# A change to a kernel

A Trainium2 kernel in raw Bass. Each change is traced through the code before it is run; then its result is given, and at the end why.

## The inputs

The reference program's inputs, by name, type and shape:

~~~text
x: float32 [8, 128, 512]
ctx_4096: float32 [8, 128, 512]
mask_BxSxS2_bk0: bool [8, 128, 128]
L0_xattn_position_bias: float32 [32, 128, 128]
L0_xattn_ln_weight: float32 [512]
L0_xattn_w_q: float32 [4096, 512]
L0_xattn_w_k: float32 [4096, 512]
L0_xattn_w_v: float32 [4096, 512]
L0_xattn_w_out: float32 [512, 4096]
L0_ffn_weight: float32 [512, 512]
L0_ffn_bias: float32 [512]
L0_ffn_gate_w: float32 [8, 512]
L0_ffn_in_channel_scale: float32 [8, 512]
L0_ffn_out_channel_scale: float32 [8, 512]
~~~

## The kernel

This version passes the check below. Parts that the changes do not touch are left out, as marked.

~~~python
from contextlib import ExitStack
import concourse.bass as bass
from concourse import mybir
F32 = mybir.dt.float32
F32R = mybir.dt.float32r
BF16 = mybir.dt.bfloat16
ALU = mybir.AluOpType
ACT = mybir.ActivationFunctionType
AX = mybir.AxisListType
P = 128
B = 8
D = 512
DC = D // P
NH = 32
HALF = B // 2
HT = HALF * P
VG = D // P
NG = NH // VG
NPAIR = NH // 2
NVG = NG // 2
E = 8
EPS = 1e-5
STACK = 64
# ... lines 24 to 28 left out
SLOT = {1: 0, 6: 1, 2: 2, 5: 3, 7: 4, 4: 5, 3: 6}
PART = {1: 0, 6: 1, 2: 1, 5: 2, 7: 2, 4: 3, 3: 3}
PARTS = (slice(0, 1), slice(1, 3), slice(3, 5), slice(5, 7))
# ... lines 32 to 35 left out
VALUES = [("V", g, t) for g in range(NVG) for t in range(HALF)]
KEYS = [("K", p) for p in range(NPAIR)]
QUERIES = [("Q", p) for p in range(NPAIR)]
def groups():
    order = KEYS[0:2]
    for g in range(NVG):
        k = 2 + 3 * g
        order = order + VALUES[4 * g:4 * g + 2] + KEYS[k:k + 1] + VALUES[4 * g + 2:4 * g + 4] + KEYS[k + 1:k + 3]
    return order + KEYS[14:] + QUERIES
# ... lines 45 to 51 stand in the diff
    def put(cycle, slot, *found):
        beside.setdefault((cycle, slot), []).extend(found)
    def weights_at(m):
        return at[KEYS[m]] if m < NPAIR else at[QUERIES[m - NPAIR]]
    for m in range(NPAIR + 2):
        k = weights_at(m)
        near = m > 0 and weights_at(m - 1) == k - 1
        if m:
            put(k, 4 if near else 1, ("WX", m + 1, 0))
        put(k, 6 if near else 5, ("WX", m + 1, 1))
        put(k + 1, 1, ("WX", m + 1, 2))
        if m <= NPAIR:
            put(k + 1, 0, ("WL", m + 2, 0))
        put(k + 1, 2, ("WX", m + 1, 3))
        if m <= NPAIR:
            put(k + 1, 2, ("WL", m + 2, 1))
# ... lines 68 to 130 left out
    def product(n, i):
        return [("P", n, i), (READ[i], n)] + ([("SAVE", n, READ[i])] if n < NKV and READ[i] in RESULT else [])
    steps = [("WARM",), ("WS", 0), *[("WX", 0, part) for part in range(4)], ("WL", 1, 0), ("WL", 1, 1), ("VL", 0), ("WS", 1),
             ("CX", 1), ("CX", 2), *product(0, 1), ("CT", "T3"), ("CT", "T1"), ("CX", 7), ("WX", 1, 0), *product(0, 2),
             *product(1, 1), ("CT", "T2"), ("CX", 6), ("P", 0, 7), ("CX", 5), *product(0, 6), ("CT", "T4"), ("CX", 3), ("CX", 4),
             *product(0, 5), *product(0, 7)[1:]]
    for k in range(at[QUERIES[1]] + 1):
# ... lines 138 to 144 left out
        for slot in range(7):
            if slot in new:
                steps += product(k, new[slot])
            if slot in old:
                steps += product(k - 1, old[slot])
            steps += beside.get((k, slot), [])
    def slot(j, early, middle, late, extra=()):
# ... lines 152 to 200 stand in the diff
    group_at = {group: n for n, group in enumerate(GROUPS)}
    def count(*kinds):
        found = [step for step in steps if step[0] in kinds]
        assert len(set(found)) == len(found)
        return {step: n + 1 for n, step in enumerate(found)}
    nth_product = {step[1:]: n for step, n in count("P").items()}
    assert len(nth_product) == 7 * len(GROUPS)
    nth_act_read = count("E1", "C11")
    nth_dve_read = count("E6", "E65", "C22", "C12", "C21")
    nth_out = {step[1:]: n for step, n in count("OUT").items()}
    nth_split = {step[1:]: n for step, n in count("WX").items()}
# ... lines 212 to 216 left out
    unit_at = {unit: j for j, unit in enumerate(UNITS)}
    with ExitStack() as ctx:
# ... lines 219 to 227 left out
        w_stage = sb("w_stage", [P, 8, 2 * P], F32)
        w_hi, w_lo = sb("w_hi", [P, 7, 2 * P], F32R), sb("w_lo", [P, 7, 2 * P], F32R)
        ring = sb("ring", [P, 3, 4, 512], F32)
        mask_neg = sb("mask_neg", [P, B, P], BF16)
        bias_raw = sb("bias_raw", [P, 2, P], F32)
# ... lines 233 to 240 left out
        logit_neg_max = sb("logit_neg_max", [P, B], F32)
# ... lines 242 to 248 left out
        x_hi, x_lo = sb("x_hi", [P, 7, 2, 512], F32R), sb("x_lo", [P, 7, 2, 512], F32R)
        k_first, v_first = sb("k_first", [P, 2, B * P], F32), sb("v_first", [P, B, 2 * P], F32)
        probs, probs_t = sb("probs", [P, 2, HALF, P], F32), sb("probs_t", [P, 2, HALF * P], F32)
        k_second, v_second = sb("k_second", [P, 2, B * P], F32), sb("v_second", [P, B, 2 * P], F32)
        o_hi, o_lo = sb("o_hi", [P, 2, B * P], F32R), sb("o_lo", [P, 2, B * P], F32R)
        wo_raw = sb("wo_raw", [P, 2, D], F32)
        wo_hi, wo_lo = sb("wo_hi", [P, 2, D], F32R), sb("wo_lo", [P, 2, D], F32R)
        ffn_bias_bc = sb("ffn_bias_bc", [P, D], F32)
        scales_raw = sb("scales_raw", [STACK, 2, D], F32)
        routing = sb("routing", [P, B, STACK], F32)
        gate_sb, exps = sb("gate_sb", [P, DC, E], F32), sb("exps", [P, B, E], F32)
        gap = sb("gap", [P, 12 * 256 - 3 * D - B * STACK - DC * E - B * E], F32)
        bias_mask = sb("bias_mask", [P, 2, HALF, P], F32)
        acc = sb("acc", [P, B, D], F32)
        k_tiles, v_tiles = [k_first, k_second], [v_first, v_second]
# ... lines 264 to 266 left out
        mask_words = early[:, 6, 0:B * P // 4].bitcast(mybir.dt.uint32)
        mask_u8 = early[:, 6, 0:B * P // 4].bitcast(mybir.dt.uint8).rearrange("p (b k) -> p b k", k=P)
        scaled_hi = x_hi[:, 0:4].rearrange("p b c t -> p b (c t)")
        scaled_lo = x_lo[:, 0:4].rearrange("p b c t -> p b (c t)")
        sign_w = x_hi[:, 4:6].rearrange("p b c t -> p (b c) t")
# ... lines 272 to 288 stand in the diff
        d_x, d_lnw, d_mask = [sem(f"d_x{n}") for n in range(4)], sem("d_lnw"), sem("d_mask")
        d_acc = sem("d_acc")
        d_k, d_v = [sem("d_k0"), sem("d_k1")], [sem("d_v0"), sem("d_v1")]
        d_bias, d_wo = [sem("d_bias0"), sem("d_bias1")], sem("d_wo")
        d_ffn_w, d_ffn_small, d_out = sem("d_ffn_w"), sem("d_ffn_small"), sem("d_out")
        pe_warm, pe_prod, pe_x, pe_s, pe_t = [sem(n) for n in ("pe_warm", "pe_prod", "pe_x", "pe_s", "pe_t")]
        pe_pv, pe_out, pe_nt, pe_gate, pe_rt = [sem(n) for n in ("pe_pv", "pe_out", "pe_nt", "pe_gate", "pe_rt")]
# ... lines 296 to 298 left out
        a_wo_hi = sem("a_wo_hi")
        a_nt, a_rexp, a_rt, a_os, a_yhi = sem("a_nt"), sem("a_rexp"), sem("a_rt"), sem("a_os"), sem("a_yhi")
# ... lines 301 to 303 left out
        v_chain, v_var, v_ms, v_sign = sem("v_chain"), sem("v_var"), sem("v_ms"), sem("v_sign")
        v_fvar, v_n, v_rmax, v_routing = sem("v_fvar"), sem("v_n"), sem("v_rmax"), sem("v_routing")
        v_y, v_ylo, v_prod, v_stats = sem("v_y"), sem("v_ylo"), sem("v_prod"), sem("v_stats")
        v_scales, v_last_res = sem("v_scales"), sem("v_last_res")
        v_vsum, v_vs4, v_xsum, v_res, v_start = sem("v_vsum"), sem("v_vs4"), sem("v_xsum"), sem("v_res"), sem("v_start")
        g_zero, g_ident, g_bm, g_wsum, g_wlo = sem("g_zero"), sem("g_ident"), sem("g_bm"), sem("g_wsum"), sem("g_wlo")
        g_wo_lo, g_xb, g_res, g_clear = sem("g_wo_lo"), sem("g_xb"), sem("g_res"), sem("g_clear")
# ... lines 311 to 316 stand in the diff
                    parts[step[0]](*step[1:])
        def banks_of(n):
            if n >= NKV + 2:
                return proj_bank
            return (proj_bank, out_bank, s_bank)[(n - NKV) % 3]
# ... lines 322 to 325 left out
        def weights_of(n):
            kind, *index = GROUPS[n]
            return index[0] + (NPAIR if kind == "Q" else 0)
        def group_with(m):
            return group_at[("K", m) if m < NPAIR else ("Q", m - NPAIR)]
        def low_done(m, part):
            if m < ON_POOL:
                return v_wlo, nth_split[m, part]
            return g_wlo, nth_split[m, part] - 4 * ON_POOL
# ... lines 335 to 344 left out
        def last_score(p):
            return max(unit_at[2 * p + k, half] for k in range(2) for half in range(2)) + 1
# ... lines 347 to 354 left out
        def _(sp):
            def pair_weights(m, row):
                w = wk if m < NPAIR else wq
                h = 2 * (m % NPAIR)
                if m and row == 0:
                    sp.wait_ge(*low_done(m - 1, 0))
                    sp.wait_ge(*low_done(m - 1, 1))
                    sp.wait_ge(g_wsum, 4 * m)
                elif m:
                    sp.wait_ge(*low_done(m - 1, 2))
                    sp.wait_ge(*low_done(m - 1, 3))
# ... lines 366 to 380 left out
            def save(n, name):
# ... lines 382 to 387 left out
                else:
                    pair, b = 2 * (2 * index[0] + i), j * HALF + index[1]
# ... lines 390 to 393 left out
            def mask_load():
# ... lines 395 to 397 left out
                sp.dma_start(lnw_bc, ln_w.rearrange("(a n) -> a n", a=1).to_broadcast([P, D])).then_inc(d_lnw, 16)
            def x_load(i):
                if i >= HALF:
                    sp.wait_ge(v_hs, i - HALF + 1)
                sp.dma_start(x_tiles[:, i % HALF], x[i]).then_inc(d_x[i % HALF], 16)
            def keys_and_values(p):
                if p >= NPAIR:
                    return
                saved(group_at["K", p])
                for t in range(HALF):
# ... lines 408 to 411 left out
                elif p == 1:
                    sp.wait_ge(pe_prod, max(last_of(n) for n in range(NKV)))
                else:
                    sp.wait_ge(pe_s, last_score(p - 2))
                sp.dma_start(k_tiles[p % 2][:], k_spill[p]).then_inc(d_k[p % 2], 16)
# ... lines 417 to 426 stand in the diff
                else:
                    sp.wait_ge(g_wo_lo, p)
                sp.dma_start(wo_raw[:], wo[p]).then_inc(d_wo, 16)
            def residual_load():
                sp.wait_ge(pe_x, B)
                for tiles in halves:
                    sp.dma_start(acc[:, tiles], x[tiles].rearrange("b t n -> t b n")).then_inc(d_acc, 16)
            def small_loads():
                sp.wait_ge(g_clear, 1)
                sp.dma_start(ffn_bias_bc[:], ffn_bias.rearrange("(a n) -> a n", a=1).to_broadcast([P, D])).then_inc(d_ffn_small, 16)
# ... lines 437 to 447 stand in the diff
                else:
# ... lines 449 to 455 stand in the diff
            pool.memset(ident[:], 0.0).then_inc(g_zero, 1)
            pool.wait_ge(g_zero, 1)
            pool.affine_select(out=ident[:], in_=ident[:], compare_op=ALU.not_equal, fill=1.0, base=0,
                               pattern=[[-1, P]], channel_multiplier=1).then_inc(g_ident, 1)
            def pair_sums(m):
                for row in range(2):
                    pool.wait_ge(d_w[row], 16 * (m + 1))
                pool.tensor_tensor(w_stage[:, 4], w_stage[:, 0], w_stage[:, 5], ALU.subtract).then_inc(g_wsum, 1)
                pool.wait_ge(g_wsum, 4 * m + 1)
                pool.tensor_tensor(w_stage[:, 1], w_stage[:, 6], w_stage[:, 4], ALU.subtract).then_inc(g_wsum, 1)
                pool.tensor_tensor(w_stage[:, 3], w_stage[:, 5], w_stage[:, 6], ALU.add).then_inc(g_wsum, 1)
                pool.wait_ge(g_wsum, 4 * m + 2)
                pool.tensor_tensor(w_stage[:, 7], w_stage[:, 2], w_stage[:, 1], ALU.subtract).then_inc(g_wsum, 1)
            def query_weights_low(m, part):
                if m < ON_POOL:
                    return
                hi, lo = split_tiles(m, part)
# ... lines 473 to 490 stand in the diff
                pool.memset(routing[:], 0.0).then_inc(g_clear, 1)
            def ffn_bias_on(i):
                if i == 0:
                    pool.wait_ge(d_ffn_small, 80)
                pool.wait_ge(v_n, i + 1)
                pool.tensor_tensor(acc[:, i, :], acc[:, i, :], ffn_bias_bc[:], ALU.add).then_inc(g_xb, 1)
            def last_sum(i):
# ... lines 498 to 501 left out
                pool.tensor_tensor(acc[:, i, :], acc[:, i, :], res_tiles[:, i % 2, :], ALU.add).then_inc(g_res, 1)
            walk({"WS": pair_sums, "WX": query_weights_low, "BM": bias_and_mask, "WO": output_weights_low, "SMALL": clear,
                  "NT": ffn_bias_on, "M": last_sum})
        @block.scalar
        def _(act):
            def first_read(n):
                act.wait_ge(pe_prod, nth_product[n, 1])
                if n >= 3 and n - 3 < NKV:
                    act.wait_ge(d_save[n % 3], 64 * (n // 3))
                elif n >= 3:
                    act.wait_ge(pe_s, last_score(n - 3 - NKV))
                act.activation(ring[:, n % 3, 0], banks_of(n)[0][:], ACT.Copy).then_inc(a_read, 1)
            def c11(n):
                act.wait_ge(pe_prod, nth_product[n, 2])
                act.activation(ring[:, n % 3, RESULT["C11"]], banks_of(n)[0][:], ACT.Copy).then_inc(a_read, 1)
            def weights_high(m, part):
                hi, _ = split_tiles(m, part)
                if part == 0:
                    act.wait_ge(d_w[0], 16 * (m + 1))
                else:
                    act.wait_ge(g_wsum, 4 * m + {1: 2, 2: 3, 3: 4}[part])
# ... lines 523 to 525 left out
                if before >= 0:
                    for i in SLOT:
                        if PART[i] == part:
                            act.wait_ge(pe_prod, nth_product[group_with(before), i])
                act.activation(hi, w_stage[:, STAGED[part]], ACT.Copy).then_inc(a_whi, 1)
            def values_high(g, i):
# ... lines 532 to 537 left out
                if g:
                    act.wait_ge(pe_prod, nth_product[group_at["V", g - 1, HALF - 1], i])
                act.activation(v_hi[:, SLOT[i]], V_SOURCE[i], ACT.Copy).then_inc(a_vhi, 1)
            def ctx_high(i):
# ... lines 542 to 545 left out
                act.activation(c_hi[:, SLOT[i]], CTX_SOURCE[i], ACT.Copy).then_inc(a_chi, 1)
# ... lines 547 to 555 left out
            def x_transposed(i):
# ... lines 557 to 560 left out
                act.activation(big_stage[:, 2 * half:2 * half + 2, :, t * P:(t + 1) * P].rearrange("p b c t -> p (b c) t"),
                               x_bank[i % 2][:].rearrange("p (c t) -> p c t", c=DC), ACT.Copy).then_inc(a_xt, 1)
            def x_high(i):
# ... lines 564 to 567 left out
                act.wait_ge(pe_prod, nth_product[group_at["V", NVG - 1, HALF - 1], i])
                act.activation(x_hi[:, SLOT[i]], X_SOURCE[i], ACT.Copy).then_inc(a_xhi, 1)
            def exponentials(j):
                act.wait_ge(v_max, j + 1)
                for b in range(HALF):
                    col = j % 2 * HALF + b
                    last = act.activation(probs[:, j % 2, b, :], probs[:, j % 2, b, :], ACT.Exp,
                                          bias=neg_max[:, col:col + 1], accum_out=row_sum[:, col:col + 1])
                last.then_inc(a_exp, 1)
            def transposed(j):
# ... lines 578 to 580 left out
                act.activation(probs_t[:, j % 2, :], t_bank[:], ACT.Copy).then_inc(a_pt, 1)
            def out_high(j):
                h, half = UNITS[j]
                act.wait_ge(pe_pv, j + 1)
                if h >= 2:
                    act.wait_ge(pe_out, max(nth_out[h // 2 - 1, half * HALF + b] for b in range(HALF)))
# ... lines 587 to 604 stand in the diff
                act.wait_ge(pe_rt, p + 1)
# ... lines 606 to 612 stand in the diff
                    act.wait_ge(v_y, 2 * p + k + 1)
                    act.activation(scaled_hi[:, 2 * k:2 * k + 2, toks], y_tiles[k].rearrange("p (c t) -> p c t", c=2),
                                   ACT.Copy).then_inc(a_yhi, 1)
            def out_scale(i):
                act.wait_ge(pe_os, i + 1)
                if i >= 4:
                    act.wait_ge(v_prod, i - 3)
                act.activation(out_scale_tiles[:, i % 4, :], out_bank[1][:], ACT.Copy).then_inc(a_os, 1)
            walk({"E1": first_read, "C11": c11, "WX": weights_high, "VX": values_high, "CX": ctx_high, "LN": layer_roots,
                  "RMS": rms_roots, "X": x_transposed, "XX": x_high, "EXP": exponentials, "T": transposed, "PV": out_high,
                  "WO": output_weights_high, "LN2": ffn_root, "TX": ffn_transposed, "G": router_exponentials,
                  "RTC": routing_transposed, "YL": scaled_high, "OS": out_scale})
        @block.vector
        def _(dve):
# ... lines 627 to 631 left out
            def e6(n):
                dve.wait_ge(pe_prod, nth_product[n, 6])
                dve.wait_ge(*read_done("E1", n))
                dve.tensor_tensor(ring[:, n % 3, 2], banks_of(n)[1][:], ring[:, n % 3, 0], ALU.add).then_inc(v_read, 1)
            def e65(n):
                dve.wait_ge(pe_prod, nth_product[n, 5])
                dve.tensor_tensor(ring[:, n % 3, 3], banks_of(n)[1][:], ring[:, n % 3, 0], ALU.add).then_inc(v_read, 1)
            def c22(n):
                dve.wait_ge(pe_prod, nth_product[n, 7])
                dve.wait_ge(*read_done("E65", n))
                dve.tensor_tensor(ring[:, n % 3, 3], banks_of(n)[0][:], ring[:, n % 3, 3], ALU.add).then_inc(v_read, 1)
            def c12(n):
                dve.wait_ge(pe_prod, nth_product[n, 3])
                dve.tensor_tensor(ring[:, n % 3, 0], banks_of(n)[1][:], ring[:, n % 3, 0], ALU.add).then_inc(v_read, 1)
            def c21(n):
                dve.wait_ge(pe_prod, nth_product[n, 4])
                dve.wait_ge(*read_done("E6", n))
                dve.tensor_tensor(ring[:, n % 3, 2], banks_of(n)[0][:], ring[:, n % 3, 2], ALU.add).then_inc(v_read, 1)
            def key_weights_low(m, part):
                if m >= ON_POOL:
                    return
                hi, lo = split_tiles(m, part)
                dve.wait_ge(a_whi, nth_split[m, part])
                dve.tensor_tensor(lo, w_stage[:, STAGED[part]], hi.bitcast(F32), ALU.subtract).then_inc(v_wlo, 1)
            def values_low(g, i):
                dve.wait_ge(a_vhi, nth_value_split[g, i])
                dve.tensor_tensor(v_lo[:, SLOT[i]], V_SOURCE[i], v_hi[:, SLOT[i]].bitcast(F32), ALU.subtract).then_inc(v_vlo, 1)
            def value_sums(g):
# ... lines 660 to 664 left out
                dve.tensor_tensor(big_stage[:, 2], big_stage[:, 0], big_stage[:, 2], ALU.subtract).then_inc(v_vsum, 1)
                dve.wait_ge(v_vsum, 3 * g + 2)
                dve.tensor_tensor(big_stage[:, 5], big_stage[:, 3], big_stage[:, 2], ALU.subtract).then_inc(v_vsum, 1)
            def value_last_sum(g):
                dve.wait_ge(v_vlo, nth_value_split[g, 5])
                dve.wait_ge(v_vsum, 3 * g + 3)
                dve.tensor_tensor(big_stage[:, 4], big_stage[:, 1], big_stage[:, 5], ALU.subtract).then_inc(v_vs4, 1)
            def ctx_sum(name):
                if name == "T3":
                    dve.wait_ge(d_ctx[2], 16)
                    dve.wait_ge(d_ctx[3], 16)
                    dve.tensor_tensor(c_sums[:, 0], c_raw[:, 3], c_raw[:, 2], ALU.subtract).then_inc(v_csum, 1)
                elif name == "T1":
                    dve.wait_ge(d_ctx[0], 16)
                    dve.tensor_tensor(c_sums[:, 1], c_raw[:, 2], c_raw[:, 0], ALU.subtract).then_inc(v_csum, 1)
# ... lines 680 to 703 left out
            def variances(half, ready):
                for i in range(B)[halves[half]]:
                    last = dve.bn_aggr(mean_var[:, i, :], stats[:, i, :])
                link(last)
                dve.tensor_scalar(var_eps[:, halves[half]], mean_var[:, halves[half], 1], EPS, None, ALU.add).then_inc(ready, 1)
            def input_statistics(half):
                for i in range(B)[halves[half]]:
                    dve.wait_ge(d_x[i % HALF], 16 * (half + 1))
                    last = dve.bn_stats(stats[:, i, :], x_tiles[:, i % HALF, :])
                link(last)
                variances(half, v_var)
            def mean_squares(half):
                tiles = halves[half]
# ... lines 717 to 721 left out
            def rms_reciprocals(half):
                dve.wait_ge(a_sqrt, ROOTS["rms", half])
                tiles = halves[half]
# ... lines 725 to 730 left out
            def normed(i):
                if i:
                    dve.wait_ge(v_h, i)
                dve.tensor_scalar(hs_tile, x_tiles[:, i % HALF, :], mean_var[:, i, 0:1], rstd[:, i:i + 1],
                                  ALU.subtract, ALU.mult).then_inc(v_hs, 1)
# ... lines 736 to 742 left out
            def x_low(i):
                dve.wait_ge(a_xhi, nth_x_split[i])
                dve.tensor_tensor(x_lo[:, SLOT[i]], X_SOURCE[i], x_hi[:, SLOT[i]].bitcast(F32), ALU.subtract).then_inc(v_xlo, 1)
            def residual(i):
                dve.wait_ge(d_acc, 16 * (i // HALF + 1))
# ... lines 748 to 750 left out
            def masks():
                dve.wait_ge(d_mask, 16)
                dve.tensor_scalar(mask_neg[:], mask_u8, -1.0, MASKED, ALU.add, ALU.mult).then_inc(v_mask, 1)
                dve.tensor_reduce(row_valid[:], mask_u8, axis=AX.X, op=ALU.max).then_inc(v_mask, 1)
            def scores(j):
                dve.wait_ge(pe_s, j + 1)
                dve.wait_ge(g_bm, j + 1)
# ... lines 758 to 762 left out
                dve.tensor_tensor(probs[:, j % 2], s_bank[j % 2][:].rearrange("p (b k) -> p b k", b=HALF),
                                  bias_mask[:, j % 2], ALU.add).then_inc(v_score, 1)
                dve.wait_ge(v_score, j + 1)
                dve.tensor_reduce(neg_max[:, halves[j % 2]], probs[:, j % 2], axis=AX.X, op=ALU.max, negate=True).then_inc(v_max, 1)
# ... lines 767 to 773 left out
            def out_low(j):
                h, half = UNITS[j]
                dve.wait_ge(a_ohi, j + 1)
                part = slice(half * HT, (half + 1) * HT)
                dve.tensor_tensor(o_lo[:, h % 2, part], o_bank[:], o_hi[:, h % 2, part].bitcast(F32),
                                  ALU.subtract).then_inc(v_olo, 1)
# ... lines 780 to 787 left out
            def signs(c):
                if c == 0:
                    dve.wait_ge(d_ffn_w, 16)
                    dve.wait_ge(pe_prod, 7 * len(GROUPS))
                    dve.wait_ge(pe_s, last_score(LAST - 2))
                link(dve.tensor_scalar(ffn_neg[:, c, :], ffn_raw[:, c, :], 0.0, None, ALU.is_lt))
                dve.scalar_tensor_tensor(out=sign_w[:, c, :], in0=ffn_raw[:, c, :], scalar=0.0, in1=ffn_neg[:, c, :],
                                         op0=ALU.is_gt, op1=ALU.subtract).then_inc(v_sign, 1)
            def ffn_statistics(b):
                dve.wait_ge(v_acc, nth_out[LAST, b])
                dve.bn_stats(stats[:, b, :], acc[:, b, :]).then_inc(v_stats, 1)
            def ffn_norms(half):
                dve.wait_ge(v_stats, (half + 1) * HALF)
                variances(half, v_fvar)
            def normal_tile(i):
                if i % HALF == 0:
                    tiles = halves[i // HALF]
# ... lines 805 to 811 stand in the diff
                                  ALU.subtract, ALU.mult).then_inc(v_n, 1)
            def split_scales():
                dve.wait_ge(d_ffn_small, 80)
                link(dve.tensor_copy(scales_split, scales_raw[:]))
                low = slice(32, 32 + E)
                dve.tensor_tensor(scales_split[low], scales_raw[low], scales_split[low].bitcast(F32),
                                  ALU.subtract).then_inc(v_scales, 1)
# ... lines 819 to 825 stand in the diff
                dve.wait_ge(a_rexp, p + 1)
                if p == 0:
                    dve.wait_ge(g_clear, 2)
                link(dve.reciprocal(exps_inv[:, pair], exps_sum[:, pair]))
                for i in (2 * p, 2 * p + 1):
                    high = routing[:, i, :].rearrange("p (a r) -> p a r", a=2)[:, :, 0:E]
                    last = dve.tensor_scalar(high.bitcast(F32R), exps[:, i, None, :].to_broadcast([P, 2, E]), exps_inv[:, i:i + 1],
                                             None, ALU.mult)
                link(last)
                for i in (2 * p, 2 * p + 1):
                    last = dve.scalar_tensor_tensor(out=routing[:, i, E:2 * E], in0=exps[:, i, :], scalar=exps_inv[:, i:i + 1],
                                                    in1=routing[:, i, 0:E], op0=ALU.mult, op1=ALU.subtract)
                last.then_inc(v_routing, 1)
            def scale_tiles(p):
                pair = slice(2 * p % 4, 2 * p % 4 + 2)
# ... lines 841 to 852 stand in the diff
                for k in range(2):
                    chunks = slice(2 * k, 2 * k + 2)
                    dve.wait_ge(a_yhi, 2 * p + k + 1)
                    dve.tensor_tensor(scaled_lo[:, chunks, toks], y_tiles[k].rearrange("p (c t) -> p c t", c=2),
                                      scaled_hi[:, chunks, toks].bitcast(F32), ALU.subtract).then_inc(v_ylo, 1)
            def scale_product(i):
# ... lines 859 to 862 left out
                dve.tensor_tensor(res_tiles[:, i % 2, :], proj_bank[i % 2][:], out_scale_tiles[:, i % 4, :],
                                  ALU.mult).then_inc(v_prod, 1)
                if i == B - 1:
                    dve.wait_ge(v_prod, B)
                    dve.wait_ge(g_xb, B)
                    dve.tensor_tensor(acc[:, i, :], acc[:, i, :], res_tiles[:, i % 2, :], ALU.add).then_inc(v_last_res, 1)
# ... lines 869 to 873 left out
                  "SCALES": split_scales, "G": logit_maxima, "ROUTE": route, "Y": scale_tiles, "YL": scaled_low, "M": scale_product})
        @block.tensor
        def _(pe):
            freed = {}
            def take(bank_tensor):
                if bank_tensor.name in freed:
                    pe.wait_ge(*freed[bank_tensor.name])
                return bank_tensor
            def read_by(bank_tensor, semaphore, value):
                freed[bank_tensor.name] = (semaphore, value)
            def both(pair, *index):
                return pair[0][index], pair[1][index]
            everything = slice(None)
            def three(to, pairs, done, first=True):
                for n, ((left_hi, left_lo), (right_hi, right_lo)) in enumerate(pairs):
                    pe.matmul(to[:], left_hi, right_hi, start=first and n == 0, stop=False, skip_group_check=True)
                    pe.matmul(to[:], left_lo, right_hi, start=False, stop=False, skip_group_check=True)
                    last = pe.matmul(to[:], left_hi, right_lo, start=False, stop=n == len(pairs) - 1, skip_group_check=True)
                last.then_inc(done, 1)
            def product(n, i):
                kind, *index = GROUPS[n]
                to = take(banks_of(n)[0 if i in FIRST_BANK else 1])
                acts, ready = ((x_hi, x_lo), (v_xlo, nth_x_split[i])) if kind == "Q" else ((c_hi, c_lo), ctx_low_done(i))
                if n in (0, NKV):
                    pe.wait_ge(*ready)
                if kind == "V":
                    if index[1] == 0:
                        pe.wait_ge(v_vlo, nth_value_split[index[0], i])
                    toks = slice(index[1] * P, (index[1] + 1) * P)
                    pairs = [(both(acts, everything, SLOT[i], c, toks), both((v_hi, v_lo), everything, SLOT[i], c)) for c in range(2)]
                else:
                    m = weights_of(n)
                    pe.wait_ge(*low_done(m, PART[i]))
                    weights = split_tiles(m, PART[i])
                    slot = SLOT[i] - PARTS[PART[i]].start
                    pairs = [(both(weights, everything, slot, slice(c * P, (c + 1) * P)), both(acts, everything, SLOT[i], c))
                             for c in range(2)]
                three(to, pairs, pe_prod, i in STARTS)
                read_by(to, *read_done(READ[i], n))
            def warm_up():
                pe.wait_ge(g_ident, 1)
                for _ in range(WARM_UP):
                    last = pe.transpose(s_bank[0][:, 0:P], ident[:], ident[:])
                last.then_inc(pe_warm, 1)
                pe.wait_ge(pe_warm, 1)
            def transpose_tile(to, tile, done):
                for c in range(DC):
                    last = pe.transpose(to[:, c * P:(c + 1) * P], tile[:, c * P:(c + 1) * P], ident[:])
                last.then_inc(done, 1)
# ... lines 923 to 926 left out
            def score(j):
# ... lines 928 to 934 left out
                for b in range(HALF):
                    keys = k_tiles[p % 2][:, i, half * HT + b * P:half * HT + (b + 1) * P]
                    last = pe.matmul(to[:, b * P:(b + 1) * P], queries[:, b * P:(b + 1) * P], keys, start=True, stop=True)
                last.then_inc(pe_s, 1)
                read_by(to, v_score, j + 1)
            def transpose_probs(j):
                pe.wait_ge(v_probs, j + 1)
                to = take(t_bank)
                for b in range(HALF):
                    last = pe.transpose(to[:, b * P:(b + 1) * P], probs[:, j % 2, b, :], ident[:])
                last.then_inc(pe_t, 1)
                read_by(to, a_pt, j + 1)
            def probs_times_values(j):
                h, half = UNITS[j]
# ... lines 949 to 951 left out
                to = take(o_bank)
                for b in range(HALF):
                    last = pe.matmul(to[:, b * P:(b + 1) * P], v_tiles[p % 2][:, half * HALF + b, i * P:(i + 1) * P],
                                     probs_t[:, j % 2, b * P:(b + 1) * P], start=True, stop=True)
                last.then_inc(pe_pv, 1)
# ... lines 957 to 977 stand in the diff
                        last = pe.matmul(to[:, i % 2 * E:i % 2 * E + E], nt_tiles[:, i % 4, c * P:(c + 1) * P], gate_sb[:, c, :],
                                         start=c == 0, stop=c == DC - 1)
                last.then_inc(pe_gate, 1)
# ... lines 981 to 987 stand in the diff
                read_by(to, a_rt, p + 1)
            def routed_scales(p):
                pe.wait_ge(a_rt, p + 1)
# ... lines 991 to 997 stand in the diff
                    last.then_inc(pe_scale, 1)
                    read_by(to, v_y, 2 * p + k + 1)
            def routed_out_scale(i):
                to = take(out_bank[1])
                pe.matmul(to[:], routing_t[:, i // 2 % 2, i % 2 * P:(i % 2 + 1) * P], scales_split[:, 1, :], start=True,
                          stop=True).then_inc(pe_os, 1)
                read_by(to, a_os, i + 1)
            def ffn_product(i):
                if i == 0:
                    pe.wait_ge(v_sign, DC)
                to = take(proj_bank[i % 2])
                toks = slice(i * P, (i + 1) * P)
                for c in range(DC):
# ... lines 1011 to 1013 left out
                    last = pe.matmul(to[:], scaled_lo[:, c, toks], sign_w[:, c, :], start=False, stop=c == DC - 1)
                last.then_inc(pe_ffn, 1)
# ... lines 1016 to 1048 left out
~~~

## The check

Each version is built for the chip and then run in the instruction-level simulator with its race detector on. The run must end, and the outputs must be finite and agree with the reference within bounds. A version can fail by a data race, a semaphore race, a deadlock, NaN or inf, wrong values, a read of memory that it has not written, or a refusal by the build. The simulator fills memory that was never written with NaN and refuses most reads of bytes that still belong to an earlier tile.

## Change 1, to the kernel above

~~~diff
--- before.py
+++ after.py
@@ -45,7 +45,11 @@
 GROUPS = groups()
 NKV = 2 * NPAIR
 LAST = NPAIR - 1
-UNITS = [(h, half) for h in range(NH - 2) for half in range(2)] + [(NH - 2, 0), (NH - 1, 0), (NH - 2, 1), (NH - 1, 1)]
+SPLIT = NH - 4
+UNITS = [(h, half) for h in range(SPLIT) for half in range(2)] + [(h, half) for half in range(2) for h in range(SPLIT, NH)]
+BIASES = list(range(SPLIT)) + 2 * list(range(SPLIT, NH))
+def bias_of(j):
+    return j // 2 if j < 2 * SPLIT else j - SPLIT
 def schedule():
     at = {group: n for n, group in enumerate(GROUPS)}
     beside = {}
@@ -152,49 +156,49 @@
         nxt = [("S", j + 1), ("EXP", j + 1)] if j + 1 < len(UNITS) else []
         norm = [("N", j + 1)] if j + 1 < len(UNITS) else []
         bias = [("BM", j + 2)] if j + 2 < len(UNITS) else []
-        load = [("BL", (j + 5) // 2)] if j % 2 and (j + 5) // 2 < NH else []
+        load = []
+        if 1 <= bias_of(j + 2) < len(BIASES) - 2 and bias_of(j + 2) != bias_of(j + 3):
+            load = [("BL", bias_of(j + 2) + 2)]
         return [*nxt, *early, *bias, *load, ("T", j), *middle, *norm, *extra, ("PV", j), *late]
     def outs(p, *which):
         return [("OUT", p, b) for b in which]
     q = at[QUERIES[0]]
-    for p in range(NPAIR):
+    for p in range(SPLIT // 2):
         j = 4 * p
         n = q + p + 2
-        has = n < len(GROUPS)
-        prod = {i: product(n, i) if has else [] for i in SLOT}
+        prod = {i: product(n, i) for i in SLOT}
         m = NPAIR + p + 2
-        def split(*parts):
-            return [("WX", m, part) for part in parts] if has else []
+        load, sums = [], []
+        if n + 1 < len(GROUPS):
+            load = [("WL", m + 1, 0), ("WL", m + 1, 1)]
+            sums = [("WS", m + 1), ("WX", m + 1, 0)]
         if p == 0:
             first = q + 1
-            steps += slot(j, product(first, 7) + prod[1], product(first, 3), [], [*split(2)])
-            steps += slot(j + 1, prod[6] + product(first, 4), prod[2], [("WO", p)], [*split(3)])
-        elif p < LAST:
-            o = p - 1
-            steps += slot(j, outs(o, 3, 4), prod[1], outs(o, 5), [*split(1)])
-            steps += slot(j + 1, outs(o, 6) + prod[6], outs(o, 7), prod[2] + [("WO", p)], [*split(2, 3)])
-        if p < LAST:
-            load = [("WL", m + 1, 0), ("WL", m + 1, 1)] if n + 1 < len(GROUPS) else []
-            sums = [("WS", m + 1), ("WX", m + 1, 0)] if n + 1 < len(GROUPS) else []
-            steps += slot(j + 2, prod[5] + prod[7], prod[3], [], [("WOL", p + 1), *load])
-            steps += slot(j + 3, prod[4] + outs(p, 0), outs(p, 1), outs(p, 2), [("KV", p + 2), *sums])
+            steps += slot(j, product(first, 7) + prod[1], product(first, 3), [], [("WX", m, 2)])
+            steps += slot(j + 1, prod[6] + product(first, 4), prod[2], [("WO", p)], [("WX", m, 3)])
         else:
             o = p - 1
-            steps += [("SIGN", c) for c in range(2)]
-            steps += slot(j, outs(o, 3, 4), outs(o, 5), [], [("SIGN", 2)])
-            steps += slot(j + 1, outs(o, 6), outs(o, 7), [("WO", p)], [("SIGN", 3), ("SCALES",)])
-            steps += slot(j + 2, outs(p, 0), outs(p, 1), [])
-            steps += [("ST", 0), ("ST", 1)]
-            steps += slot(j + 3, outs(p, 2), outs(p, 3), [])
-            steps += [("ST", 2), ("ST", 3), ("LN2", 0)]
-    p = LAST
-    steps += [("NT", 0), ("NT", 1), ("OUT", p, 4), ("ST", 4), ("TX", 0), ("TX", 1), ("NT", 2), ("NT", 3), ("OUT", p, 5),
-              ("G", 0), ("ST", 5), ("TX", 2), ("TX", 3), ("ROUTE", 0), ("OUT", p, 6), ("RT", 0), ("RTC", 0), ("ST", 6), ("G", 1),
-              ("R", 0), ("ROUTE", 1), ("RTC", 1), ("Y", 0), ("OUT", p, 7), ("YL", 0), ("RT", 1), ("ST", 7), ("R", 1), ("OS", 0),
-              ("LN2", 1), ("NT", 4), ("NT", 5), ("Y", 1), ("NT", 6), ("NT", 7), ("M", 0), ("OS", 1), ("M", 1), ("TX", 4), ("TX", 5),
-              ("YL", 1), ("G", 2), ("ROUTE", 2), ("TX", 6), ("TX", 7), ("OS", 2), ("M", 2), ("RT", 2), ("RTC", 2), ("G", 3), ("R", 2),
-              ("OS", 3), ("Y", 2), ("YL", 2), ("ROUTE", 3), ("M", 3), ("OS", 4), ("M", 4), ("RT", 3), ("RTC", 3), ("OS", 5), ("R", 3),
-              ("Y", 3), ("YL", 3), ("M", 5), ("OS", 6), ("M", 6), ("OS", 7), ("M", 7)]
+            steps += slot(j, outs(o, 3, 4), prod[1], outs(o, 5), [("WX", m, 1)])
+            steps += slot(j + 1, outs(o, 6) + prod[6], outs(o, 7), prod[2] + [("WO", p)], [("WX", m, 2), ("WX", m, 3)])
+        steps += slot(j + 2, prod[5] + prod[7], prod[3], [], [("WOL", p + 1), *load])
+        steps += slot(j + 3, prod[4] + outs(p, 0), outs(p, 1), outs(p, 2), [("KV", p + 2), *sums])
+    j = 2 * SPLIT
+    a, b, c = SPLIT // 2 - 1, SPLIT // 2, SPLIT // 2 + 1
+    steps += [("FW",)]
+    steps += slot(j, outs(a, 3), outs(a, 4), [], [("WO", b), ("SIGN", 0), ("WOL", c)])
+    steps += slot(j + 1, [], outs(a, 5), [], [("SIGN", 1), ("WO", c)])
+    steps += slot(j + 2, outs(b, 0), outs(b, 1, 2, 3), [], [("SIGN", 2)])
+    steps += slot(j + 3, outs(a, 6), outs(a, 7), [], [("SIGN", 3), ("SCALES",)])
+    steps += slot(j + 4, [], outs(c, 0, 1), [], [])
+    steps += slot(j + 5, outs(c, 2), outs(c, 3), [], [("ST", 0), ("ST", 1)])
+    steps += slot(j + 6, outs(b, 4, 5) + [("ST", 2), ("ST", 3), ("LN2", 0)], outs(b, 6, 7), [("NT", 2), ("NT", 3)], [("NT", 0), ("NT", 1)])
+    steps += slot(j + 7, [("TX", 0), ("TX", 1)], [("TX", 2), ("TX", 3)], [("G", 0), ("G", 1)])
+    steps += [*outs(c, 4), ("ST", 4), ("ROUTE", 0), *outs(c, 5), ("RT", 0), ("RTC", 0), ("ST", 5), ("ROUTE", 1), *outs(c, 6), ("ST", 6),
+              ("R", 0), ("RT", 1), ("RTC", 1), *outs(c, 7), ("ST", 7), ("LN2", 1), ("Y", 0), ("R", 1), ("YL", 0), ("OS", 0), ("OS", 1),
+              ("NT", 4), ("NT", 5), ("M", 0), ("TX", 4), ("TX", 5), ("Y", 1), ("NT", 6), ("NT", 7), ("M", 1), ("G", 2), ("YL", 1),
+              ("TX", 6), ("TX", 7), ("ROUTE", 2), ("OS", 2), ("M", 2), ("G", 3), ("RT", 2), ("RTC", 2), ("ROUTE", 3), ("OS", 3), ("R", 2),
+              ("M", 3), ("RT", 3), ("RTC", 3), ("Y", 2), ("YL", 2), ("OS", 4), ("R", 3), ("OS", 5), ("M", 4), ("Y", 3), ("YL", 3), ("M", 5),
+              ("OS", 6), ("M", 6), ("OS", 7), ("M", 7)]
     return steps
 def xattn_ffn(nc, x, ctx_t, mask, pos_bias, ln_w, wq, wk, wv, wo, ffn_w, ffn_bias, gate_t, scales, out):
     steps = schedule()
@@ -272,17 +276,16 @@
         routing_t = x_hi[0:STACK, 6, 0].rearrange("p (a t) -> p a t", a=2)
         scales_split = x_lo[0:STACK, 4]
         ffn_raw = w_stage[:].rearrange("p (c h) t -> p c (h t)", h=2)
-        y_tiles = [w_stage[:, 2 * k:2 * k + 2].rearrange("p h t -> p (h t)") for k in range(2)]
-        res_tiles = w_stage[:, 4:8].rearrange("p (r h) t -> p r (h t)", h=2)
+        nt_tiles = ffn_raw
+        y_tiles = [wo_raw[:, k] for k in range(2)]
+        res_tiles = k_first[:, 0].rearrange("p (r n) -> p r n", r=2)
         ffn_neg = ring[:, (NKV + LAST - 2) % 3]
-        n_tiles = ring[:, (NKV + LAST - 1) % 3]
-        nt_tiles = k_first[:].rearrange("p h (r n) -> p (h r) n", r=2)
+        n_tiles = ffn_neg
         out_scale_tiles = v_first[:].rearrange("p (i r) n -> p i (r n)", r=2)
         proj_bank = [bank("proj0"), bank("proj1")]
         out_bank = [bank("out0"), bank("out1")]
         s_bank = [bank("s0"), bank("s1")]
         t_bank, o_bank = bank("t"), bank("o")
-        in_scale_bank = [o_bank, s_bank[1]]
         x_bank = [t_bank, o_bank]
         d_w, d_big, d_ctx = [sem("d_w0"), sem("d_w1")], sem("d_big"), [sem(f"d_ctx{n}") for n in range(4)]
         d_save = [sem(f"d_save{n}") for n in range(3)]
@@ -311,6 +314,20 @@
         ON_POOL = NPAIR + 3
         halves = [slice(0, HALF), slice(HALF, B)]
         ROOTS = {("ln", 0): 1, ("rms", 0): 2, ("ln", 1): 3, ("rms", 1): 4, ("ffn", 0): 5, ("ffn", 1): 6}
+        def output_tiles(p):
+            if p == SPLIT // 2:
+                return [tiles[:, 0:4].rearrange("p (k a) t -> p k (a t)", a=2) for tiles in (w_hi, w_lo)]
+            if p == SPLIT // 2 + 1:
+                return x_lo[:, 5], x_lo[:, 6]
+            return wo_hi[:], wo_lo[:]
+        def ffn_bank(i):
+            return proj_bank[i % 2] if i < HALF else s_bank[i % 2]
+        def gate_bank(p):
+            return proj_bank[p] if p < 2 else t_bank
+        def routing_bank(p):
+            return proj_bank[p] if p < 2 else s_bank[0]
+        def in_scale_bank(p, k):
+            return proj_bank[k] if p < 2 else (o_bank, s_bank[1])[k]
         def walk(parts):
             for step in steps:
                 if step[0] in parts:
@@ -417,10 +434,10 @@
                 if p >= 2:
                     sp.wait_ge(pe_pv, last_score(p - 2))
                 sp.dma_start(v_tiles[p % 2][:], v_spill[p]).then_inc(d_v[p % 2], 16)
-            def bias_load(h):
-                if h >= 2:
-                    sp.wait_ge(g_bm, max(unit_at[h - 2, half] for half in range(2)) + 1)
-                sp.dma_start(bias_raw[:, h % 2], pos_bias[h]).then_inc(d_bias[h % 2], 16)
+            def bias_load(i):
+                if i >= 2:
+                    sp.wait_ge(g_bm, max(j for j in range(len(UNITS)) if bias_of(j) == i - 2) + 1)
+                sp.dma_start(bias_raw[:, i % 2], pos_bias[BIASES[i]]).then_inc(d_bias[i % 2], 16)
             def output_weights(p):
                 if p == 0:
                     sp.wait_ge(pe_prod, max(last_of(n) for n in range(NKV)))
@@ -437,11 +454,10 @@
                 for row in (0, E, 32):
                     sp.dma_start(scales_raw[row:row + E], scales).then_inc(d_ffn_small, 16)
                 sp.dma_start(gate_sb[:], gate_t).then_inc(d_ffn_small, 16)
-            def ffn_weights(c):
-                if c == 0:
-                    for part in range(4):
-                        sp.wait_ge(*low_done(2 * NPAIR - 1, part))
-                    sp.dma_start(ffn_raw, ffn_w).then_inc(d_ffn_w, 16)
+            def ffn_weights():
+                for part in range(4):
+                    sp.wait_ge(*low_done(2 * NPAIR - 1, part))
+                sp.dma_start(ffn_raw, ffn_w).then_inc(d_ffn_w, 16)
             def store(i):
                 if i < B - 1:
                     sp.wait_ge(g_res, i + 1)
@@ -449,7 +465,7 @@
                     sp.wait_ge(v_last_res, 1)
                 sp.dma_start(out[i], acc[:, i, :]).then_inc(d_out, 16)
             walk({"WL": pair_weights, "VL": value_weights, "SAVE": save, "ML": mask_load, "XL": x_load, "KV": keys_and_values,
-                  "BL": bias_load, "WOL": output_weights, "AL": residual_load, "SMALL": small_loads, "SIGN": ffn_weights, "M": store})
+                  "BL": bias_load, "WOL": output_weights, "AL": residual_load, "SMALL": small_loads, "FW": ffn_weights, "M": store})
             sp.wait_ge(d_out, 16 * B)
         @block.gpsimd
         def _(pool):
@@ -473,18 +489,19 @@
                 pool.wait_ge(a_whi, nth_split[m, part])
                 pool.tensor_tensor(lo, w_stage[:, STAGED[part]], hi.bitcast(F32), ALU.subtract).then_inc(g_wlo, 1)
             def bias_and_mask(j):
-                h, half = UNITS[j]
-                pool.wait_ge(d_bias[h % 2], 16 * (h // 2 + 1))
+                half, i = UNITS[j][1], bias_of(j)
+                pool.wait_ge(d_bias[i % 2], 16 * (i // 2 + 1))
                 if j < 2:
                     pool.wait_ge(v_mask, 2)
                     pool.wait_ge(pe_prod, last_of(group_with(NPAIR - 1)))
                 else:
                     pool.wait_ge(v_score, j - 1)
-                pool.tensor_tensor(bias_mask[:, j % 2], bias_raw[:, h % 2][:, None, :].to_broadcast([P, HALF, P]),
+                pool.tensor_tensor(bias_mask[:, j % 2], bias_raw[:, i % 2][:, None, :].to_broadcast([P, HALF, P]),
                                    mask_neg[:, halves[half], :], ALU.add).then_inc(g_bm, 1)
             def output_weights_low(p):
+                hi, lo = output_tiles(p)
                 pool.wait_ge(a_wo_hi, p + 1)
-                pool.tensor_tensor(wo_lo[:], wo_raw[:], wo_hi[:].bitcast(F32), ALU.subtract).then_inc(g_wo_lo, 1)
+                pool.tensor_tensor(lo, wo_raw[:], hi.bitcast(F32), ALU.subtract).then_inc(g_wo_lo, 1)
             def clear():
                 pool.wait_ge(pe_prod, max(last_of(n) for n in range(NKV)))
                 pool.memset(scales_raw[:], 0.0).then_inc(g_clear, 1)
@@ -587,18 +604,20 @@
                 act.activation(o_hi[:, h % 2, half * HT:(half + 1) * HT], o_bank[:], ACT.Copy).then_inc(a_ohi, 1)
             def output_weights_high(p):
                 act.wait_ge(d_wo, 16 * (p + 1))
-                if p:
+                if p >= SPLIT // 2:
+                    act.wait_ge(pe_prod, 7 * len(GROUPS))
+                elif p:
                     act.wait_ge(pe_out, max(nth_out[p - 1, b] for b in range(B)))
-                act.activation(wo_hi[:], wo_raw[:], ACT.Copy).then_inc(a_wo_hi, 1)
+                act.activation(output_tiles(p)[0], wo_raw[:], ACT.Copy).then_inc(a_wo_hi, 1)
             def ffn_transposed(i):
                 act.wait_ge(pe_nt, i + 1)
                 if i >= 4:
                     act.wait_ge(v_y, 2 * (i // 2 - 1))
-                act.activation(nt_tiles[:, i % 4, :], s_bank[i % 2][:], ACT.Copy).then_inc(a_nt, 1)
+                act.activation(nt_tiles[:, i % 4, :], ffn_bank(i)[:], ACT.Copy).then_inc(a_nt, 1)
             def router_exponentials(p):
                 act.wait_ge(v_rmax, p + 1)
                 for i in (2 * p, 2 * p + 1):
-                    last = act.activation(exps[:, i, :], t_bank[:, i % 2 * E:i % 2 * E + E], ACT.Exp,
+                    last = act.activation(exps[:, i, :], gate_bank(p)[:, i % 2 * E:i % 2 * E + E], ACT.Exp,
                                           bias=logit_neg_max[:, i:i + 1], accum_out=exps_sum[:, i:i + 1])
                 last.then_inc(a_rexp, 1)
             def routing_transposed(p):
@@ -606,7 +625,7 @@
                 if p >= 2:
                     act.wait_ge(pe_scale, 2 * (p - 1))
                     act.wait_ge(pe_os, 2 * (p - 1))
-                act.activation(routing_t[:, p % 2, :], s_bank[0][0:STACK, 0:2 * P], ACT.Copy).then_inc(a_rt, 1)
+                act.activation(routing_t[:, p % 2, :], routing_bank(p)[0:STACK, 0:2 * P], ACT.Copy).then_inc(a_rt, 1)
             def scaled_high(p):
                 toks = slice(2 * p * P, 2 * (p + 1) * P)
                 for k in range(2):
@@ -805,7 +824,7 @@
                     dve.wait_ge(a_sqrt, ROOTS["ffn", i // HALF])
                     link(dve.reciprocal(rstd[:, tiles], std[:, tiles]))
                 if i < 4:
-                    dve.wait_ge(pe_s, last_score(LAST - 1))
+                    dve.wait_ge(v_sign, DC)
                 else:
                     dve.wait_ge(pe_nt, i - 3)
                 dve.tensor_scalar(n_tiles[:, i % 4, :], acc[:, i, :], mean_var[:, i, 0:1], rstd[:, i:i + 1],
@@ -819,7 +838,7 @@
             def logit_maxima(p):
                 pair = slice(2 * p, 2 * p + 2)
                 dve.wait_ge(pe_gate, p + 1)
-                dve.tensor_reduce(logit_neg_max[:, pair], t_bank[:, 0:2 * E].rearrange("p (t e) -> p t e", t=2), axis=AX.X,
+                dve.tensor_reduce(logit_neg_max[:, pair], gate_bank(p)[:, 0:2 * E].rearrange("p (t e) -> p t e", t=2), axis=AX.X,
                                   op=ALU.max, negate=True).then_inc(v_rmax, 1)
             def route(p):
                 pair = slice(2 * p, 2 * p + 2)
@@ -841,12 +860,12 @@
                 for k in range(2):
                     dve.wait_ge(pe_scale, 2 * p + k + 1)
                     if p == 0:
-                        dve.wait_ge(v_sign, DC)
+                        dve.wait_ge(g_wo_lo, NPAIR)
                     else:
                         dve.wait_ge(v_ylo, 2 * p - 1 + k)
                     nt_pair = nt_tiles[:, pair, :].rearrange("p r (c t) -> p c r t", c=DC)[:, 2 * k:2 * k + 2]
                     dve.tensor_tensor(y_tiles[k].rearrange("p (c r t) -> p c r t", c=2, r=2),
-                                      in_scale_bank[k][:].rearrange("p (c r t) -> p c r t", c=2, r=2), nt_pair,
+                                      in_scale_bank(p, k)[:].rearrange("p (c r t) -> p c r t", c=2, r=2), nt_pair,
                                       ALU.mult).then_inc(v_y, 1)
             def scaled_low(p):
                 toks = slice(2 * p * P, 2 * (p + 1) * P)
@@ -957,21 +976,22 @@
                 read_by(to, v_olo, j + 1)
             def output(p, b):
                 n = nth_out[p, b]
+                tiles = output_tiles(p)
                 pe.wait_ge(g_wo_lo, p + 1)
                 pe.wait_ge(v_olo, max(unit_at[2 * p + k, b // HALF] for k in range(2)) + 1)
                 to = take(out_bank[n % 2])
                 toks = slice(b * P, (b + 1) * P)
-                three(to, [(both((o_hi, o_lo), everything, k, toks), both((wo_hi, wo_lo), everything, k, everything))
+                three(to, [(both((o_hi, o_lo), everything, k, toks), both(tiles, everything, k, everything))
                            for k in range(2)], pe_out)
                 read_by(to, v_acc, n)
             def ffn_transpose(i):
                 pe.wait_ge(v_n, i + 1)
-                transpose_tile(take(s_bank[i % 2]), n_tiles[:, i % 4, :], pe_nt)
-                read_by(s_bank[i % 2], a_nt, i + 1)
+                transpose_tile(take(ffn_bank(i)), n_tiles[:, i % 4, :], pe_nt)
+                read_by(ffn_bank(i), a_nt, i + 1)
             def router(p):
                 if p == 0:
                     pe.wait_ge(d_ffn_small, 80)
-                to = take(t_bank)
+                to = take(gate_bank(p))
                 for i in (2 * p, 2 * p + 1):
                     pe.wait_ge(a_nt, i + 1)
                     for c in range(DC):
@@ -981,7 +1001,7 @@
                 read_by(to, a_rexp, p + 1)
             def transpose_routing(p):
                 pe.wait_ge(v_routing, p + 1)
-                to = take(s_bank[0])
+                to = take(routing_bank(p))
                 for i in (2 * p, 2 * p + 1):
                     last = pe.transpose(to[0:STACK, i % 2 * P:(i % 2 + 1) * P], routing[:, i, :], ident[:])
                 last.then_inc(pe_rt, 1)
@@ -991,7 +1011,7 @@
                 if p == 0:
                     pe.wait_ge(v_scales, 1)
                 for k in range(2):
-                    to = take(in_scale_bank[k])
+                    to = take(in_scale_bank(p, k))
                     for c in (2 * k, 2 * k + 1):
                         last = pe.matmul(to[:, c % 2 * 2 * P:(c % 2 + 1) * 2 * P], scales_split[:, 0, c * P:(c + 1) * P],
                                          routing_t[:, p % 2, :], start=True, stop=True)
~~~

### Trace

1. Hunks, in the diff's order.
 - `SPLIT = 28`, `UNITS`, `BIASES`, `bias_of`: unit order and bias numbering.
 - `schedule()`: `BL` steps, main loop `range(14)`, and a new list for units 56 to 63 and the tail.
 - Aliases: `nt_tiles = ffn_raw` (`w_stage`), `y_tiles` in `wo_raw`, `res_tiles` in `k_first`, `n_tiles = ffn_neg`; the fixed `in_scale_bank` list goes.
 - New helpers `output_tiles`, `ffn_bank`, `gate_bank`, `routing_bank`, `in_scale_bank(p, k)`.
 - SP: `bias_load(i)`, and `ffn_weights` as its own step `FW`.
 - Pool: `bias_and_mask`, `output_weights_low`.
 - ACT: `output_weights_high` uses the new tiles; TX, G and RTC read the new banks.
 - DVE: the wait in NT becomes `v_sign`, G reads the new bank, Y waits on `g_wo_lo` and uses the new bank.
 - PE: output weights, TX, G, RT and R use the new tiles and banks.

2. Units and biases. `UNITS[56:60]` is (28,0) to (31,0), and `[60:64]` is (28,1) to (31,1). `bias_of(55)` = 27, `bias_of(56)` = 28, `bias_of(63)` = 35; `BIASES` has 36 entries and `BIASES[32]` = 28. `BL` for j=1: `bias_of(3)`=1 and `bias_of(4)`=2 give BL 3, as before. j=53 gives 29, j=54 gives 30, and j=59 gives 35; j=60 gives `bias_of(62)`=34, which fails `< 34`. `bias_load(35)` waits `g_bm` 62, that is BM 61, placed in slot 59 ahead of its load. Each slot of `bias_raw` is reread only after its Pool reader, so this closes.

3. Can `o_hi` be overwritten early by interleaved pairs? `out_high(58)` with h=30, half 0 waits for `nth_out[14, 0..3]`. `outs(b, 0)` and `outs(b, 1, 2, 3)` stand in slot 58 before its PV. h=28, half 1 (unit 60) needs outputs 13, 4..7, placed by slot 59. h=30, half 1 (unit 62) needs 14, 4..7, placed in slot 62 before its PV. Outputs (15, 0..3) need units 58 and 59 and stand in slots 60 and 61. All are reachable.

4. Output weights. For p=14, `w_hi[:, 0:4]` becomes [128, 2, 512], written after `act.wait_ge(pe_prod, 7 * len(GROUPS))`, so every product reading it has finished; `w_lo` follows through `a_wo_hi`. For p=15, `x_lo[:, 5]` and `x_lo[:, 6]` are disjoint from `scaled_lo` (0:4) and `scales_split` (4), with the same wait. WOL 15 waits `g_wo_lo` 15, hence Pool's WO 14, placed just before it in slot 56. Shapes match and the order is acyclic.

5. Aliases. `ffn_neg = ring[:, 45 % 3]` is slot 0, the queries of pair 13. SIGN 0 waits `last_score(13)` = 56. Pairs 14 and 15 use slots 1 and 2, which nothing overwrites now. `n_tiles` shares slot 0 but its first four writes wait `v_sign` 4. `nt_tiles` covers `ffn_raw`; ACT writes it after `pe_nt`, which follows `v_n`, which follows `v_sign` 4, so the sign reads are over. `y_tiles` in `wo_raw` wait `g_wo_lo` 16, the last Pool read. `res_tiles` in `k_first` are written after DVE's own wait on `pe_s` 64 in `scores(63)`. No race appears here.

6. PE banks at slot 63. TX 0 to 3 use proj0, proj1, proj0, proj1, leaving `freed` at `a_nt` 3 and 4. G 0 takes proj0 and leaves (`a_rexp`, 1). G 1 takes proj1 and leaves (`a_rexp`, 2). ACT's G waits `v_rmax`, so both readers are covered by `a_rexp`.

7. The tail now puts pairs 0 and 1 of three different stages into the same two banks. The list reads `("ROUTE", 1), *outs(c, 6), ("ST", 6), ("R", 0), ("RT", 1), ("RTC", 1), *outs(c, 7), ("ST", 7), ("LN2", 1), ("Y", 0)`. The PE step map lies in lines left out. Its unassigned routines with four calls are `transpose_routing` and `routed_scales`, and the steps are RT and R. RT 0 precedes R 0, and `routed_scales(0)` needs `a_rt` 1, so RT must be the transpose and R the scales; the reverse would stop the passing kernel.

8. PE by hand.
 - RT 0: `take(routing_bank(0))` = proj0, waits `a_rexp` 1, leaves (`a_rt`, 1).
 - R 0, k=0: `in_scale_bank(0, 0)` = proj0, waits `a_rt` 1, leaves (`v_y`, 1).
 - R 0, k=1: `in_scale_bank(0, 1)` = proj1, waits `a_rexp` 2. `read_by(to, v_y, 2 * p + k + 1)` leaves (`v_y`, 2).
 - RT 1: `to = take(routing_bank(1))` is proj1, so PE waits for `v_y` >= 2.
 - OUT (15, 7) comes after that wait on PE.

9. Does `v_y` 2 come without OUT (15, 7)? The printed increment is in `scale_tiles`, step Y 0 on DVE. Ahead of Y 0 on DVE stands ST 7: `dve.wait_ge(v_acc, nth_out[LAST, b])` with b=7. `(15, 7)` is the last OUT step, so its number is 8·16 = 128. The accumulating routine's lines are left out, but `read_by(to, v_acc, n)` makes `v_acc` the reader's mark of that output bank. LN2 1 also stands ahead of Y 0 and waits `v_stats` 8, which includes ST 7. So Y 0 cannot be reached until OUT (15, 7) has run.

10. The cycle: PE at RT 1 waits for Y 0; Y 0 is behind ST 7 in DVE's stream; ST 7 needs the last output; that output is behind RT 1 in PE's stream. Can PE go around? The Trainium skill's page on TensorE allows only LDWEIGHTS to be pulled ahead, with matmuls staying in program order, and describes VectorE as strict FIFO. ACT cannot help: RTC 1 waits `pe_rt` 2.

11. Why did the old order not meet this? There the transpose used `s_bank[0]` and the scales `[o_bank, s_bank[1]]`, so the `take` of RT 1 waited only for `a_rt` 1. Moreover Y 0 stood before OUT (15, 7), and RT 1 after it. The new banks add the `v_y` edge and the new order puts Y 0 behind the last output.

12. Remaining pairs. RT 2 and RT 3 use `s_bank[0]`, R 2 and R 3 use `o_bank` and `s_bank[1]`, and G 2 and G 3 use `t_bank`. TX 4 to 7 use the s banks, released by `a_nt`. RT 2 follows TX 6, whose ACT copy waits `v_y` 4, and Y 1 stands earlier on DVE. No second cycle shows.

13. Weighing: the buffer reuse and counts of steps 2 to 6 hold. The cycle in steps 8 to 10 depends on no timing and precedes the end of every run. The only unseen support is the PE and DVE step maps, which the passing order pins down. The forecast is a deadlock at RT 1 on proj1.

Verdict before the run: it deadlocks (chance of passing: 4 in 100).

### Result

The version deadlocked.

~~~text
DeadlockException: Deadlock detected!
simulate(): machine quiescent with 18 timeline(s) still parked — deadlock:
  core 0 I-10810: parked on SemWait { wait: SyncWait { sync_type: semaphore, id: 178, ant_name: Some("v_y"), wait_mode: sem_ge_imm, wait_value: Some(2), wait_reg: None }, receive_overhead_ns: 29 }
  core 0 I-1440: parked on SemWait { wait: SyncWait { sync_type: semaphore, id: 175, ant_name: Some("v_n"), wait_mode: sem_ge_imm, wait_value: Some(5), wait_reg: None }, receive_overhead_ns: 35 }
  core 0 I-3079: parked on SemWait { wait: SyncWait { sync_type: semaphore, id: 136, ant_name: Some("pe_rt"), wait_mode: sem_ge_imm, wait_value: Some(2), wait_reg: None }, receive_overhead_ns: 8 }
[cut]
~~~

## Trying a fix

Steps 8 to 10 found this: parked `v_y` >= 2 is RT 1 on proj1. M 0 likely hides a second cycle: PE needs `v_y` 3 for proj0, while DVE's M 0 precedes Y 1. Taking R's first pairs off `proj_bank` removes both; reordering RT 1 removes one.

~~~diff
--- before.py
+++ after.py
@@ -328,5 +328,5 @@
             return proj_bank[p] if p < 2 else s_bank[0]
         def in_scale_bank(p, k):
-            return proj_bank[k] if p < 2 else (o_bank, s_bank[1])[k]
+            return (o_bank, s_bank[1])[k]
         def walk(parts):
             for step in steps:
~~~

RT 1 now needs `a_rexp` 2, and M 0 and M 1 need `a_rt` 1 and 2. R 0 needs `v_olo` 64 and likely `v_score` 64, both ahead of Y 0. The new edge is TX 5 on `s_bank[1]`, waiting for `v_y` 4, but Y 1 needs nothing from TX 5. No space is added. The left-out routines and races hidden by the deadlock remain the risk, judged small. Chance of passing: 86 in 100.

The patched version passed the check.

The passing run bears out that taking R's first pairs off `proj_bank` ends the deadlock; no chip ran the patched version. It cures the fault, giving up `proj_bank` for R 0 and R 1. "The new edge is TX 5" is short: R 1 on `s_bank[1]` now waits for `v_y` 2, and R 2 on `o_bank` for `v_y` 3; Y 0 needs nothing from R 1, and Y 1 nothing from R 2. The M 0 cycle rests partly on left-out lines, and no run tested it alone. Moving RT 1 before R 0 and Y 1 before M 0 is another place for a fix, not run here.

## Why change 1 failed

The deciding rule comes from the code and the Trainium skill's page on TensorE: a bank's `take` waits for the last reader noted by `read_by`, matmuls stay in program order, and VectorE is strict FIFO. A chip would hang too, since the streams and semaphores are the same (not run). In the passing kernel RT used `s_bank[0]`, and Y 0 stood before output 7 and RT 1 after it.

The trace in hindsight. Steps 8 to 10 decided it.

Step 12 goes wrong in "No second cycle shows". R 1 leaves (`v_y`, 3) on proj0. M 0, by its use of `proj_bank[i % 2]` likely `ffn_product`, then takes proj0 and waits for Y 1. On DVE, `("M", 0)` stands before `("Y", 1)` and reads the product of M 0. That cycle lay behind the first.

Steps 7 and 9 rest partly on the step maps and the accumulating routine, which are left out; the parked waits fit them. Step 13 is therefore wrong to call the step maps the only unseen support.

To carry over. When stages are moved into shared PSUM banks and the step list is reordered, write down for each `take` the last reader it waits for, and check that neither this reader nor anything ahead of it on its own engine needs, directly or through another engine, work that the waiting engine issues later. Continue after the first cycle, pair by pair.
